# A change to a kernel

A Trainium2 kernel in raw Bass. Each change is traced through the code before it is run; then its result is given, and at the end why.

## The inputs

From the reference program:

~~~python
kernel_name = 'mk_lm_tower_d2_tok_ids1024_r4_09b19f'
~~~

The reference program's inputs, by name, type and shape:

~~~text
x: int32 [2, 1024]
L0_tok_W0: float32 [8000, 512]
L0_tok_W1: float32 [512, 256]
L0_attn_w_qkv: float32 [768, 256]
L0_attn_w_proj: float32 [256, 256]
L0_attn_b_proj: float32 [256]
L0_ffn_router_w: float32 [8, 256]
L0_ffn_router_b: float32 [8]
L0_ffn_gate_up_w: float32 [8, 512, 256]
L0_ffn_gate_up_b: float32 [8, 512]
L0_ffn_down_w: float32 [8, 256, 256]
L0_ffn_down_b: float32 [8, 256]
L1_attn_Wq: float32 [256, 256]
L1_attn_Wk: float32 [256, 256]
L1_attn_Wv: float32 [256, 256]
L1_attn_Wo: float32 [256, 256]
L1_ffn_w1: float32 [1024, 256]
L1_ffn_b1: float32 [1024]
L1_ffn_w2: float32 [256, 1024]
L1_ffn_b2: float32 [256]
~~~

## The kernel

This version passes the check below. Parts that the changes do not touch are left out, as marked.

~~~python
from contextlib import ExitStack
import concourse.bass as bass
from concourse import mybir
F32 = mybir.dt.float32
F32R = mybir.dt.float32r
BF16 = mybir.dt.bfloat16
I32 = mybir.dt.int32
U32 = mybir.dt.uint32
ALU = mybir.AluOpType
ACT = mybir.ActivationFunctionType
AX = mybir.AxisListType
P = 128
EPS = 1e-5
NEG = -1e30
CAP = 40.0
def lm_tower(nc, ids, W0, w1_tok, wqkv0, wproj0, bproj0, router_w, router_b, expert_w, gate_up_b,
# ... lines 17 to 19 left out
    D = out.shape[1]
    B = 2
    TB = NT // B
    T = TB * P
    KT = KD // P
    KC = D // P
    H, HD = 16, 16
    G = H // 4
    NG = B * G
    NE = router_w.shape[2]
    HC = w1.shape[1]
    QC = T // 512
    CW = 4 * HD
    KR = 6 * HD
    Q_PARTS, K_PARTS = (0, 0, 0, 1, 1, 2), (0, 1, 2, 0, 1, 0)
    STRIPS = [(qc, i, 512 - P * max(0, i - 4 * qc)) for qc in range(QC) for i in range(4 * qc + 4)]
    NC_ = T // 512
    NS = len(STRIPS)
    UNITS = [(m, pair) for m in range(NS) for pair in range(2)]
    NU = len(UNITS)
    LAST = {qc: max(m for m, s in enumerate(STRIPS) if s[0] == qc) for qc in range(QC)}
    scratch = nc.dram_tensor("qk_parts", (2, 2, 3, B * D, T), BF16, kind="Internal").ap()
    with ExitStack() as ctx:
        semaphores = []
        def sem(name):
            semaphores.append(ctx.enter_context(nc.semaphore(name)))
            return semaphores[-1]
# ... lines 47 to 49 left out
        def sb(name, shape, dt=F32, scope=ctx):
            return scope.enter_context(nc.sbuf_tensor(name, shape, dt))
        ps = ctx.enter_context(nc.psum_tensor("ps", [P, 8, 512], F32))
# ... lines 53 to 68 left out
        ident = sb("ident", [P, P])
        identb = sb("identb", [P, P], BF16)
        mask_qk = sb("mask_qk", [P, P], BF16)
# ... lines 72 to 89 left out
        def embed_phase():
            with ExitStack() as scope:
# ... lines 92 to 191 left out
                def _(pe):
                    pe.wait_ge(const_made, 1 + 9)
                    pe.wait_ge(w_in["tok"], 1 + 16)
                    with pe.Fori(0, B) as b:
                        for t in range(TB + 1):
                            if t < TB:
                                pe.wait_ge(gathered[t], 16 * (b + 1))
                                pe.wait_ge(rows_Tc, 1 + TB * b + max(t - 1, 0))
                                for k in range(KT):
                                    last = nc.tensor.transpose(ps[:, t % 2, k * P:(k + 1) * P],
                                                               rows[:, t, k * P:(k + 1) * P], ident[:])
                                last.then_inc(rows_T, 1)
                            if t >= 1:
                                pe.wait_ge(rows_Tc, 1 + TB * b + t)
                                pe.wait_ge(h_ready, 1 + TB * b + max(t - 2, 0))
                                for k in range(KT):
                                    last = nc.tensor.matmul(ps[:, 2 + (t - 1) % 2, 0:D],
# ... lines 209 to 212 left out
                    for n in range(len(W_BLOCKS) // 4):
                        if n >= 4:
                            pe.wait_ge(wT_lo, 1 + n - 3)
                        for i in range(4):
                            kind, r, c = W_BLOCKS[4 * n + i]
                            src = (sgn_w1 if kind == "w1" else sgn_w2)[:, r, c * P:(c + 1) * P]
                            last = nc.tensor.transpose(ps[:, 4 + n % 4, i * P:(i + 1) * P], src, ident[:])
# ... lines 220 to 263 left out
        def ln_tensor(pe, n):
            for c in range(NC_):
                pe.wait_ge(xn_done, 1 + TB * n + 4 * c + 4)
                for k in range(KC):
                    for i in range(4):
                        last = nc.tensor.transpose(ps[:, KC * c + k, i * P:(i + 1) * P],
# ... lines 270 to 276 left out
        def qkv_phase(layer, v_all):
            with ExitStack() as scope:
                xT = sb(f"xT{layer}", [P, KC, T], scope=scope)
                splits = sb(f"splits{layer}", [P, 2, 3, 512], BF16, scope=scope)
                rest = sb(f"rest{layer}", [P, 2, 512], scope=scope)
# ... lines 282 to 285 left out
                def _(dve):
                    with dve.Fori(0, B) as b:
# ... lines 288 to 290 left out
                        for u in range(NF):
# ... lines 292 to 298 left out
                            nc.vector.tensor_tensor(splits[:, u % 2, 2, :], rest[:, u % 2, :], splits[:, u % 2, 1, :],
                                                    ALU.subtract).then_inc(qk_lo, 1)
                @block.scalar
                def _(act):
                    with act.Fori(0, B) as b:
# ... lines 304 to 307 left out
                        for u in range(NF):
                            act.wait_ge(qk_ps, 1 + NF * m + u + 1)
                            act.wait_ge(qk_out[u % 2], 1 + 16 * (NF // 2 * m + u // 2))
                            nc.scalar.activation(splits[:, u % 2, 0, :], ps[:, 4 + u % 2, :], ACT.Copy,
                                                 scale=factor(u)).then_inc(qk_hi, 1)
                        for t in range(TB):
                            act.wait_ge(v_ps, 1 + TB * m + t + 1)
                            plain(act)
                            nc.scalar.activation(v_all[:, bass.ds(b * G, G), t, :],
# ... lines 317 to 319 left out
                def _(pe):
                    if layer == 0:
                        pe.wait_ge(w_in["qkv0"], 1 + 16)
                    else:
                        pe.wait_ge(w_in["rest"], 1 + 16 * 10)
                    with pe.Fori(0, B) as b:
# ... lines 326 to 330 left out
                        for u in range(NF):
                            qk, f, c = u // 4, u // 2 % 2, u % 2
                            pe.wait_ge(qk_r, 1 + NF * m + max(u - 1, 0))
                            for k in range(KC):
                                last = nc.tensor.matmul(ps[:, 4 + u % 2, :],
# ... lines 336 to 338 left out
                            last.then_inc(qk_ps, 1)
                        for t in range(TB):
                            pe.wait_ge(v_done, 1 + TB * m + max(t - 1, 0))
                            for k in range(KC):
                                last = nc.tensor.matmul(ps[:, 6 + t % 2, 0:D], xT[:, k, t * P:(t + 1) * P],
                                                        wqkv_sb[layer][:, k, 2 * D:3 * D],
                                                        start=(k == 0), stop=(k == KC - 1))
                            last.then_inc(v_ps, 1)
                @block.sync
                def _(sp):
                    with sp.Fori(0, B) as b:
                        m = b + B * layer
                        for u in range(NF):
                            qk, f, c = u // 4, u // 2 % 2, u % 2
                            sp.wait_ge(qk_lo, 1 + NF * m + u + 1)
                            dst = scratch[layer, qk, :, bass.ds(b * D + f * P, P), c * 512:(c + 1) * 512]
                            sp.dma_start(dst.rearrange("r p t -> p r t"),
                                         splits[:, u % 2, :, :]).then_inc(qk_out[u % 2], 16)
                    for x in range(2):
                        sp.wait_ge(qk_out[x], 1 + 16 * NF // 2 * B * (layer + 1))
                if layer == 0:
                    @block.gpsimd
                    def _(pool):
                        pool.wait_ge(w_in["rest"], 1 + 16 * 10)
                        with pool.Fori(0, B) as b:
                            pool.wait_ge(xn_done, 1 + TB * (b + 1))
                            for t in range(TB):
# ... lines 366 to 372 stand in the diff
            for qk, parts in ((0, Q_PARTS), (1, K_PARTS)):
                for r, part in enumerate(parts):
                    src = scratch[layer, qk, part, bass.ds(it * CW, CW), :]
                    sp.dma_start(stacks[r * HD:(r + 1) * HD, i, qk, :, :],
                                 src.rearrange("(j d) t -> d j t", d=HD)).then_inc(stack_in[layer][i], 16)
# ... lines 378 to 388 stand in the diff
            diag = i >= 4 * qc
            q0 = qc * 512 + 512 - cols
            last = nc.tensor.matmul(dst[:, 0:cols], stack[0:rows_, 1, j, i * P:(i + 1) * P],
                                    stack[0:rows_, 0, j, q0:q0 + cols], start=True, stop=not diag)
            if diag:
                last = nc.tensor.matmul(dst[:, 0:P], identb[:], mask_kq[:], start=False, stop=True)
            return last
        def pe_values(pe, n, m, bank, vg, probs, NP):
            qc, i, cols = STRIPS[m]
            if m == 0:
                pe.wait_ge(vg_ready, 1 + n + 1)
            if i == 0:
                pe.wait_ge(oT_done, 1 + QC * n + qc)
            for j in range(4):
                u = 2 * m + j // 2
                last = nc.tensor.matmul(ps[32 * j:32 * j + 32, bank, 512 - cols:512], vg[:, i, j, :],
                                        probs[:, u % NP, j % 2, 0:cols], start=(i == 0), stop=(m == LAST[qc]))
            last.then_inc(pv_done, 1)
        def act_sums(act, n, qc, bank, oT):
            act.wait_ge(pv_done, 1 + NS * n + LAST[qc] + 1)
            act.wait_ge(o_ps, 1 + QC * n + qc)
            nc.scalar.activation(oT[:], ps[:, bank, :], ACT.Copy).then_inc(oT_done, 1)
        def pe_token_major(pe, n, qc, bank, oT):
            pe.wait_ge(oT_done, 1 + QC * n + qc + 1)
            pe.wait_ge(attn_done, 1 + QC * n + qc)
            for i in range(4):
                last = nc.tensor.transpose(ps[:, bank, i * P:(i + 1) * P], oT[:, i * P:(i + 1) * P], ident[:])
            last.then_inc(o_ps, 1)
        def dve_norm(dve, layer, n, it, qc, bank, dsum, rden, attn):
            o = ps[:, bank, :].rearrange("p (i j c) -> p i j c", i=4, j=4)
            dve.wait_ge(o_ps, 1 + QC * n + qc + 1)
            nc.vector.tensor_scalar(dsum[:], o[:, :, :, HD], 1e-9 if layer == 0 else 0.0, None,
                                    ALU.add).then_inc(dsum_done, 1)
            dve.wait_ge(dsum_done, 1 + QC * n + qc + 1)
            nc.vector.reciprocal(rden[:], dsum[:]).then_inc(rden_done, 1)
            dve.wait_ge(rden_done, 1 + QC * n + qc + 1)
            nc.vector.tensor_tensor(
                attn[:, qc * 4:qc * 4 + 4, bass.ds(it * CW, CW)].rearrange("p i (j d) -> p i j d", j=4), o[:, :, :, 0:HD],
# ... lines 427 to 433 stand in the diff
        SQ = ["act" if u % 8 == 1 else "pool" for u in range(NU)]
        CAPPED = [u % 4 != 3 for u in range(NU)]
        def count(flags, u=NU - 1):
# ... lines 437 to 552 stand in the diff
            with ExitStack() as scope:
                attnT = sb(f"attnT{layer}", [P, 2, KC, 512], scope=scope)
                block = scope.enter_context(nc.Block())
                NQ = NT // 4
                @block.tensor
                def _(pe):
                    for n in range(NQ + 1):
                        if n < NQ:
                            for k in range(KC):
                                pe.wait_ge(at_done, 1 + KC * (NQ * layer + max(n - 1, 0)))
                                for i in range(4):
                                    b, t = n * 4 // TB, n * 4 % TB + i
                                    src = attn[:, t, b * D + k * P:b * D + (k + 1) * P]
                                    last = nc.tensor.transpose(ps[:, KC * (n % 2) + k, i * P:(i + 1) * P], src, ident[:])
                                last.then_inc(at_ps, 1)
                        if n >= 1:
                            pe.wait_ge(at_done, 1 + KC * (NQ * layer + n))
                            for i in range(4):
                                t = (n - 1) * 4 + i
                                pe.wait_ge(proj_done, 1 + NT * layer + max(t - 3, 0))
                                for k in range(KC):
                                    last = nc.tensor.matmul(ps[:, 4 + t % 4, 0:D],
                                                            attnT[:, (n - 1) % 2, k, i * P:(i + 1) * P],
                                                            wproj_sb[layer][:, k, :], start=(k == 0), stop=(k == KC - 1))
                                last.then_inc(proj_ps, 1)
# ... lines 578 to 586 left out
                def _(dve):
                    for t in range(NT):
                        dve.wait_ge(proj_ps, 1 + NT * layer + t + 1)
                        nc.vector.tensor_tensor(h[:, t, :], h[:, t, :], ps[:, 4 + t % 4, 0:D],
                                                ALU.add).then_inc(proj_done, 1)
        rw_split, r_ps, r_step, top_done, cw_exp, cw_done, cwT_ps, cwT_done, db_ps, db_done = (
            sem(n) for n in ("rw_split", "r_ps", "r_step", "top_done", "cw_exp", "cw_done", "cwT_ps", "cwT_done",
                             "db_ps", "db_done"))
        gu_ps, sig_done, up_done, g_done, ga_done, a_done, ah_done, al_done, dn_ps, dn_done = (
            sem(n) for n in ("gu_ps", "sig_done", "up_done", "g_done", "ga_done", "a_done", "ah_done", "al_done",
                             "dn_ps", "dn_done"))
        wh_done, wl_done = sem("wh_done"), sem("wl_done")
        ew_in = [sem("ew_in0"), sem("ew_in1")]
# ... lines 600 to 602 left out
        def products(dst, lhs, rhs, n_k, stop=True):
            terms = [(k, a, b) for k in range(n_k) for a, b in ((0, 0), (1, 0), (0, 1))]
            for n, (k, a, b) in enumerate(terms):
                last = nc.tensor.matmul(dst, lhs(a, k), rhs(b, k), start=(n == 0), stop=(n == len(terms) - 1))
            return last
        def experts_phase():
            with ExitStack() as scope:
# ... lines 610 to 655 left out
                def _(dve):
# ... lines 657 to 663 left out
                    def step(ins, k):
                        ins.then_inc(r_step, 1)
                        dve.wait_ge(r_step, 1 + k)
# ... lines 667 to 731 left out
                def _(act):
# ... lines 733 to 737 left out
                    with act.Fori(0, NE // 2) as e2:
                        for par in range(2):
                            e = 2 * e2 + par
                            act.wait_ge(ew_in[par], 1 + 16 * (e2 + 1))
                            act.wait_ge(dn_ps, 1 + 4 * NCH * e - (4 * NCH if par else 0))
                            nc.scalar.activation(w_hl[0][:, par, :], raw[:, par, :], ACT.Copy).then_inc(wh_done, 1)
                            for c in range(NCH):
                                for hc in range(2):
# ... lines 746 to 749 left out
                                    nc.scalar.activation(sig[:, hc, :], ps[:, 2 * hc, :], ACT.Sigmoid,
                                                         bias=sgb_sb[:, e, hc:hc + 1], scale=1.702).then_inc(sig_done, 1)
# ... lines 752 to 756 left out
                def _(pe):
                    with pe.Fori(0, B) as b:
# ... lines 759 to 766 left out
                    for t in range(NT + 1):
                        if t < NT:
                            pe.wait_ge(cwT_done, 1 + max(t - 1, 0))
                            nc.tensor.transpose(ps[0:NE, 5 + t % 2, 0:P], cw[:, t, :], ident[:]).then_inc(cwT_ps, 1)
# ... lines 771 to 776 left out
                    with pe.Fori(0, NE // 2) as e2:
                        for par in range(2):
                            e = 2 * e2 + par
                            pe.wait_ge(wh_done, 1 + e + 1)
                            pe.wait_ge(wl_done, 1 + 1 + e + 1)
                            for c in range(NCH + 1):
                                n = NCH * e + c
                                if c < NCH:
                                    for hc in range(2):
                                        pe.wait_ge(g_done, 1 + 2 * NCH * e + max(2 * c + hc - 1, 0))
                                        for gu in range(2):
                                            f = gu * 2 * P + hc * P
                                            last = products(ps[:, 2 * hc + gu, :],
                                                            lambda x, k: guw[x][:, par, k, f:f + P],
                                                            lambda x, k: x_hl[x][:, k, c * 512:(c + 1) * 512], KC)
                                        last.then_inc(gu_ps, 1)
                                if c >= 1:
                                    pe.wait_ge(al_done, 1 + 2 * n)
                                    for t in range(4):
                                        pe.wait_ge(dn_done, 1 + 4 * NCH * e + max(4 * (c - 2) + t + 1, 0))
                                        products(ps[:, 4 + t, 0:D],
                                                 lambda x, k: a_hl[x][:, (c - 1) % 2, k, t * P:(t + 1) * P],
                                                 lambda x, k: dnw[x][:, par, k, :], 2).then_inc(dn_ps, 1)
        MAXES = [(j, t, k0, min(512, (t + 1) * P - k0)) for t in range(TB) for j in range(4)
                 for k0 in range(0, (t + 1) * P, 512)]
        NM = len(MAXES)
        M_END = 19
        def maxes_after(u):
            return range(NM * min(u, M_END) // M_END, NM * min(u + 1, M_END) // M_END)
        am_ps, am_done, am_all, mT_ps, m_step, m_out = (
            sem(n) for n in ("am_ps", "am_done", "am_all", "mT_ps", "m_step", "m_out"))
# ... lines 808 to 816 stand in the diff
                mx1 = sb("mx1", [P, 4, TB], scope=scope)
                mx2 = sb("mx2", [P, 4, TB], scope=scope)
# ... lines 819 to 831 stand in the diff
                        sp.wait_ge(m_step, 1 + 4 * (n + 1))
                        for x in range(3):
                            sp.dma_start(stacks[KR + x:KR + x + 1, i, 0, :, :].rearrange("o j (t q) -> o (j t) q", q=P),
                                         m_parts[:, x, :]).then_inc(m_out, 16)
                    sp.wait_ge(ones_done, 1 + 1)
# ... lines 837 to 919 stand in the diff
                            dve.wait_ge(am_ps, 1 + NM * n + w + 1)
                            if w == 0:
                                dve.wait_ge(mT_ps, 1 + n)
# ... lines 923 to 929 stand in the diff
                        dve.wait_ge(mT_ps, 1 + n + 1)
                        dve.wait_ge(m_out, 1 + 48 * n)
                        src = ps[0:4 * TB, 7, 0:P]
                        nc.vector.tensor_scalar(m_parts[:, 0, :], src, -1.0, None, ALU.mult).then_inc(m_step, 1)
                        dve.wait_ge(m_step, 1 + 4 * n + 1)
                        nc.vector.scalar_tensor_tensor(m_rest[:], src, -1.0, m_parts[:, 0, :], ALU.mult,
                                                       ALU.subtract).then_inc(m_step, 1)
                        dve.wait_ge(m_step, 1 + 4 * n + 2)
                        nc.vector.tensor_copy(m_parts[:, 1, :], m_rest[:]).then_inc(m_step, 1)
                        dve.wait_ge(m_step, 1 + 4 * n + 3)
                        nc.vector.tensor_tensor(m_parts[:, 2, :], m_rest[:], m_parts[:, 1, :],
                                                ALU.subtract).then_inc(m_step, 1)
# ... lines 942 to 969 stand in the diff
        def mlp_phase():
            with ExitStack() as scope:
                x_hl = [sb(f"mlp_x{n}", [P, KC, T], F32R, scope=scope) for n in range(2)]
                hid = sb("hid", [P, 4, 512], scope=scope)
                hT = [sb(f"hT{n}", [P, 2, HC, 512], F32R, scope=scope) for n in range(2)]
                block = scope.enter_context(nc.Block())
                @block.vector
                def _(dve):
                    with dve.Fori(0, B) as b:
                        ln_vector(dve, b + 3 * B, b)
                        dve.wait_ge(hid_ps, 1 + HC * NC_ * b)
                        ln_low_parts(dve, b + 3 * B, lambda k, c: x_hl[0][:, k, c * 512:(c + 1) * 512],
                                     lambda k, c: x_hl[1][:, k, c * 512:(c + 1) * 512])
                        for c in range(NC_ + 1):
# ... lines 984 to 990 left out
                            if c >= 1:
                                for t in range(4):
# ... lines 993 to 995 left out
                                    nc.vector.tensor_tensor(h[:, w, :], h[:, w, :], ps[:, 6 + t % 2, 0:D],
                                                            ALU.add).then_inc(mo_done, 1)
                @block.gpsimd
                def _(pool):
                    with pool.Fori(0, B) as b:
                        pool.wait_ge(xn_done, 1 + TB * (b + 3 * B + 1))
                        for t in range(TB):
                            nc.gpsimd.tensor_tensor(h[:, b * TB + t, :], h[:, b * TB + t, :], b2_sb[:],
                                                    ALU.add).then_inc(b2_done, 1)
                @block.scalar
                def _(act):
                    with act.Fori(0, B) as b:
# ... lines 1008 to 1020 left out
                def _(pe):
                    with pe.Fori(0, B) as b:
# ... lines 1023 to 1066 left out
        for layer in range(2):
            with ExitStack() as scope:
                v_all = sb(f"v_all{layer}", [P, NG, TB, CW], scope=scope)
                stacks = sb(f"stacks{layer}", [P, 3 if layer else 2, 2, 4, T], BF16, scope=scope)
                attn = sb(f"attn{layer}", [P, TB, B * D], scope=scope)
# ... lines 1072 to 1081 left out
def kernel(**inputs):
# ... lines 1083 to 1086 left out
    D = 256
# ... lines 1088 to 1124 left out
~~~

## The check

Each version is built for the chip and then run in the instruction-level simulator with its race detector on. The run must end, and the outputs must be finite and agree with the reference within bounds. A version can fail by a data race, a semaphore race, a deadlock, NaN or inf, wrong values, a read of memory that it has not written, or a refusal by the build. The simulator fills memory that was never written with NaN and refuses most reads of bytes that still belong to an earlier tile.

## Change 1, to the kernel above

~~~diff
--- before.py
+++ after.py
@@ -366,7 +366,7 @@
                                 nc.gpsimd.tensor_tensor(h[:, b * TB + t, :], h[:, b * TB + t, :], bproj_sb[:],
                                                         ALU.add).then_inc(res_bias, 1)
         stack_in = [[sem(f"stack_in{n}{i}") for i in range(3)] for n in range(2)]
-        stack_free, vg_made, vg_ready, vg_free = sem("stack_free"), sem("vg_made"), sem("vg_ready"), sem("vg_free")
+        vg_made, vg_ready = sem("vg_made"), sem("vg_ready")
         pv_done, oT_done, o_ps, dsum_done, rden_done, attn_done = (
             sem(n) for n in ("pv_done", "oT_done", "o_ps", "dsum_done", "rden_done", "attn_done"))
         def load_stack(sp, layer, it, i, stacks):
@@ -378,11 +378,10 @@
         def make_vg(pool, layer, vg):
             nc.gpsimd.memset(vg[:], 0.0).then_inc(vg_made, 1)
             pool.wait_ge(vg_made, 1 + 2 * layer + 1)
-            nc.gpsimd.memset(vg[:, :, :, HD:HD + 1], 1.0).then_inc(vg_made, 1)
+            nc.gpsimd.memset(vg[:, :, :, :, HD:HD + 1], 1.0).then_inc(vg_made, 1)
             pool.wait_ge(vg_made, 1 + 2 * layer + 2)
-        def copy_values(pool, n, it, vg, v_all):
-            pool.wait_ge(vg_free, 1 + n)
-            nc.gpsimd.tensor_copy(vg[:, :, :, 0:HD],
+        def copy_values(it, i, vg, v_all):
+            nc.gpsimd.tensor_copy(vg[:, i, :, :, 0:HD],
                                   v_all[:, it, :, :].rearrange("p t (j d) -> p t j d", j=4)).then_inc(vg_ready, 1)
         def pe_scores(dst, stack, m, j, rows_):
             qc, i, cols = STRIPS[m]
@@ -427,7 +426,25 @@
                 rden[:].rearrange("p i (j o) -> p i j o", o=1).to_broadcast((P, 4, 4, HD)),
                 ALU.mult).then_inc(attn_done, 1)
         def turn(step, lag, after):
-            return [qc for qc in range(QC - 1) if step == 2 * LAST[qc] + 1 + lag + after]
+            return [qc for qc in range(QC) if step == 2 * LAST[qc] + 1 + lag + after]
+        def reach(n):
+            return 1 + (max(n, 0) if isinstance(n, int) else n)
+        def over_groups(eng, per, tail, step):
+            def rest(it, rnd, i, last):
+                for s in range(tail, NU):
+                    step(it, rnd, i, s)
+                for s in range(tail):
+                    if not last:
+                        step(it + 1, rnd + (i + 1) // per, (i + 1) % per, s)
+                    step(it, rnd, i, NU + s)
+            for s in range(tail):
+                step(0, 0, 0, s)
+            rounds = (NG - 2) // per
+            with eng.Fori(0, rounds) as rnd:
+                for i in range(per):
+                    rest(per * rnd + i, rnd, i, False)
+            for it in range(per * rounds, NG):
+                rest(it, it // per, it % per, it == NG - 1)
         sc_ps, cap_done, e_done, ln_done, mx_done = (
             sem(n) for n in ("sc_ps", "cap_done", "e_done", "ln_done", "mx_done"))
         sq_done = {e: sem(f"sq_{e}") for e in ("pool", "dve", "act")}
@@ -437,116 +454,114 @@
             return sum(1 for x in flags[:u + 1] if x)
         def softplus_attention(v_all, stacks, attn):
             LAG, NP, NX = 6, 6, 4
+            TAIL = LAG + 3
             with ExitStack() as scope:
                 probs = sb("soft_probs", [P, NP, 2, 512], scope=scope)
                 soft = sb("soft", [P, NX, 2, 512], scope=scope)
-                vg = sb("vg0", [P, TB, 4, 32], scope=scope)
+                vg = sb("vg0", [P, 2, TB, 4, 32], scope=scope)
                 oT = sb("oT0", [P, 512], scope=scope)
                 dsum = sb("dsum0", [P, 4, 4], scope=scope)
                 rden = sb("rden0", [P, 4, 4], scope=scope)
                 block = scope.enter_context(nc.Block())
                 @block.sync
                 def _(sp):
-                    with sp.Fori(0, NG // 2) as i2:
-                        for par in range(2):
-                            it = 2 * i2 + par
-                            sp.wait_ge(stack_free, 1 + it + 1)
-                            load_stack(sp, 0, it, par, stacks)
+                    for i in range(2):
+                        load_stack(sp, 0, i, i, stacks)
+                    with sp.Fori(0, NG // 2 - 1) as rnd:
+                        for i in range(2):
+                            sp.wait_ge(sc_ps, 1 + NU * (2 * rnd + i + 1))
+                            load_stack(sp, 0, 2 * rnd + i + 2, i, stacks)
                 @block.tensor
                 def _(pe):
-                    pe.sem_inc(stack_free, 2)
-                    with pe.Fori(0, NG // 2) as i2:
-                        for par in range(2):
-                            it = 2 * i2 + par
-                            pe.wait_ge(stack_in[0][par], 1 + 16 * 12 * (i2 + 1))
-                            for step in range(NU + LAG):
-                                if step < NU:
-                                    u = step
-                                    m, pair = UNITS[u]
-                                    pe.wait_ge(mx_done, 1 + NU * it + u + 1)
-                                    for jj in range(2):
-                                        last = pe_scores(ps[:, 2 * (u % 3) + jj, :], stacks[:, par], m,
-                                                         2 * pair + jj, KR)
-                                    last.then_inc(sc_ps, 1)
-                                v = step - LAG
-                                if v >= 0 and v % 2 == 1:
-                                    for e in ("pool", "dve", "act"):
-                                        if e in SQ[v - 1:v + 1]:
-                                            own = [x == e for x in SQ]
-                                            pe.wait_ge(sq_done[e], 1 + count(own) * it + count(own, v))
-                                    pe_values(pe, it, v // 2, 6, vg, probs, NP)
-                                for qc in turn(step, LAG, 2):
-                                    pe_token_major(pe, it, qc, 7, oT)
-                            pe_token_major(pe, it, QC - 1, 7, oT)
-                            pe.sem_inc(stack_free, 1)
-                            pe.sem_inc(vg_free, 1)
+                    def step(it, rnd, i, s):
+                        if s == 0:
+                            pe.wait_ge(stack_in[0][i], 1 + 16 * 12 * (rnd + 1))
+                        if s < NU:
+                            m, pair = UNITS[s]
+                            pe.wait_ge(mx_done, reach(NU * it + s - 2))
+                            for jj in range(2):
+                                last = pe_scores(ps[:, 2 * (s % 3) + jj, :], stacks[:, i], m, 2 * pair + jj, KR)
+                            last.then_inc(sc_ps, 1)
+                        v = s - LAG
+                        if 0 <= v < NU and v % 2 == 1:
+                            for e in ("pool", "dve", "act"):
+                                if e in SQ[v - 1:v + 1]:
+                                    own = [x == e for x in SQ]
+                                    pe.wait_ge(sq_done[e], 1 + count(own) * it + count(own, v))
+                            pe_values(pe, it, v // 2, 6, vg[:, i], probs, NP)
+                        for qc in turn(s, LAG, 2):
+                            pe_token_major(pe, it, qc, 7, oT)
+                    over_groups(pe, 2, TAIL, step)
                 @block.scalar
                 def _(act):
                     act.preload_act_table_set("natural_log_exp_and_others")
-                    with act.Fori(0, NG) as it:
-                        for u in range(NU):
-                            cols = STRIPS[UNITS[u][0]][2]
-                            x = soft[:, u % NX, :, 0:cols]
-                            if CAPPED[u]:
-                                act.wait_ge(cap_done, 1 + count(CAPPED) * it + count(CAPPED, u))
+                    def step(it, rnd, i, s):
+                        if s < NU:
+                            cols = STRIPS[UNITS[s][0]][2]
+                            x = soft[:, s % NX, :, 0:cols]
+                            if CAPPED[s]:
+                                act.wait_ge(cap_done, 1 + count(CAPPED) * it + count(CAPPED, s))
                             else:
-                                act.wait_ge(sc_ps, 1 + NU * it + u + 1)
-                                act.wait_ge(mx_done, 1 + 3 + NU * it + max(u - NX + 1, 0))
-                                nc.scalar.activation(x, ps[:, 2 * (u % 3):2 * (u % 3) + 2, 0:cols],
+                                act.wait_ge(sc_ps, 1 + NU * it + s + 1)
+                                act.wait_ge(mx_done, reach(NU * it + s - NX + 1))
+                                nc.scalar.activation(x, ps[:, 2 * (s % 3):2 * (s % 3) + 2, 0:cols],
                                                      ACT.Abs).then_inc(abs_done, 1)
                                 own = [not y for y in CAPPED]
-                                act.wait_ge(abs_done, 1 + count(own) * it + count(own, u))
-                            nc.scalar.activation(x, x, ACT.Exp, scale=1.0 if CAPPED[u] else -1.0).then_inc(e_done, 1)
-                            act.wait_ge(e_done, 1 + NU * it + u + 1)
+                                act.wait_ge(abs_done, 1 + count(own) * it + count(own, s))
+                            nc.scalar.activation(x, x, ACT.Exp, scale=1.0 if CAPPED[s] else -1.0).then_inc(e_done, 1)
+                            act.wait_ge(e_done, 1 + NU * it + s + 1)
                             nc.scalar.activation(x, x, ACT.Ln, bias=1.0).then_inc(ln_done, 1)
-                            if u >= 2 and SQ[u - 2] == "act":
-                                pr = probs[:, (u - 2) % NP, :, 0:STRIPS[UNITS[u - 2][0]][2]]
-                                act.wait_ge(mx_done, 1 + 3 + NU * it + u - 1)
-                                nc.scalar.activation(pr, pr, ACT.Square).then_inc(sq_done["act"], 1)
-                            for qc in turn(u, LAG, 0):
-                                act_sums(act, it, qc, 6, oT)
-                        act_sums(act, it, QC - 1, 6, oT)
+                        v = s - 2
+                        if 0 <= v < NU and SQ[v] == "act":
+                            pr = probs[:, v % NP, :, 0:STRIPS[UNITS[v][0]][2]]
+                            act.wait_ge(mx_done, 1 + NU * it + v + 1)
+                            nc.scalar.activation(pr, pr, ACT.Square).then_inc(sq_done["act"], 1)
+                        for qc in turn(s, LAG, 0):
+                            act_sums(act, it, qc, 6, oT)
+                    over_groups(act, 1, TAIL, step)
                 @block.vector
                 def _(dve):
-                    dve.sem_inc(mx_done, 3)
-                    with dve.Fori(0, NG) as it:
-                        for u in range(NU + 1):
-                            if u < NU and CAPPED[u]:
-                                cols = STRIPS[UNITS[u][0]][2]
-                                dve.wait_ge(sc_ps, 1 + NU * it + u + 1)
-                                dve.wait_ge(mx_done, 1 + 3 + NU * it + max(u - NX + 1, 0))
-                                nc.vector.tensor_scalar(soft[:, u % NX, :, 0:cols],
-                                                        ps[:, 2 * (u % 3):2 * (u % 3) + 2, 0:cols],
-                                                        CAP, None, ALU.min).then_inc(cap_done, 1)
-                            if u >= 1:
-                                v = u - 1
-                                cols = STRIPS[UNITS[v][0]][2]
-                                pr = probs[:, v % NP, :, 0:cols]
-                                sc = ps[:, 2 * (v % 3):2 * (v % 3) + 2, 0:cols]
-                                x = soft[:, v % NX, :, 0:cols]
-                                dve.wait_ge(ln_done, 1 + NU * it + v + 1)
-                                dve.wait_ge(pv_done, 1 + NS * it + max(v // 2 - NP // 2 + 1, 0))
-                                if CAPPED[v]:
-                                    nc.vector.tensor_tensor(pr, sc, x, ALU.max).then_inc(mx_done, 1)
-                                else:
-                                    nc.vector.scalar_tensor_tensor(pr, sc, 0.0, x, ALU.max,
-                                                                   ALU.add).then_inc(mx_done, 1)
-                                if SQ[v] == "dve":
-                                    dve.wait_ge(mx_done, 1 + 3 + NU * it + v + 1)
-                                    nc.vector.tensor_tensor(pr, pr, pr, ALU.mult).then_inc(sq_done["dve"], 1)
-                            for qc in turn(u, LAG, 3):
-                                dve_norm(dve, 0, it, it, qc, 7, dsum, rden, attn)
-                        dve_norm(dve, 0, it, it, QC - 1, 7, dsum, rden, attn)
+                    def step(it, rnd, i, s):
+                        if s < NU and CAPPED[s]:
+                            cols = STRIPS[UNITS[s][0]][2]
+                            dve.wait_ge(sc_ps, 1 + NU * it + s + 1)
+                            dve.wait_ge(mx_done, reach(NU * it + s - NX + 1))
+                            nc.vector.tensor_scalar(soft[:, s % NX, :, 0:cols],
+                                                    ps[:, 2 * (s % 3):2 * (s % 3) + 2, 0:cols],
+                                                    CAP, None, ALU.min).then_inc(cap_done, 1)
+                        v = s - 1
+                        if 0 <= v < NU:
+                            cols = STRIPS[UNITS[v][0]][2]
+                            pr = probs[:, v % NP, :, 0:cols]
+                            sc = ps[:, 2 * (v % 3):2 * (v % 3) + 2, 0:cols]
+                            x = soft[:, v % NX, :, 0:cols]
+                            dve.wait_ge(ln_done, 1 + NU * it + v + 1)
+                            dve.wait_ge(pv_done, reach(NS * it + v // 2 - NP // 2 + 1))
+                            if CAPPED[v]:
+                                nc.vector.tensor_tensor(pr, sc, x, ALU.max).then_inc(mx_done, 1)
+                            else:
+                                nc.vector.scalar_tensor_tensor(pr, sc, 0.0, x, ALU.max,
+                                                               ALU.add).then_inc(mx_done, 1)
+                            if SQ[v] == "dve":
+                                dve.wait_ge(mx_done, 1 + NU * it + v + 1)
+                                nc.vector.tensor_tensor(pr, pr, pr, ALU.mult).then_inc(sq_done["dve"], 1)
+                        for qc in turn(s, LAG, 3):
+                            dve_norm(dve, 0, it, it, qc, 7, dsum, rden, attn)
+                    over_groups(dve, 1, TAIL + 1, step)
                 @block.gpsimd
                 def _(pool):
                     make_vg(pool, 0, vg)
-                    with pool.Fori(0, NG) as it:
-                        copy_values(pool, it, it, vg, v_all)
-                        for v in range(NU):
-                            if SQ[v] == "pool":
-                                pr = probs[:, v % NP, :, 0:STRIPS[UNITS[v][0]][2]]
-                                pool.wait_ge(mx_done, 1 + 3 + NU * it + v + 1)
-                                nc.gpsimd.tensor_tensor(pr, pr, pr, ALU.mult).then_inc(sq_done["pool"], 1)
+                    for i in range(2):
+                        copy_values(i, i, vg, v_all)
+                    def step(it, rnd, i, s):
+                        if s < NU and SQ[s] == "pool":
+                            pr = probs[:, s % NP, :, 0:STRIPS[UNITS[s][0]][2]]
+                            pool.wait_ge(mx_done, 1 + NU * it + s + 1)
+                            nc.gpsimd.tensor_tensor(pr, pr, pr, ALU.mult).then_inc(sq_done["pool"], 1)
+                        if s == NU + LAG and not (isinstance(it, int) and it >= NG - 2):
+                            pool.wait_ge(pv_done, 1 + NS * (it + 1))
+                            copy_values(it + 2, i, vg, v_all)
+                    over_groups(pool, 2, TAIL, step)
         abs_done = sem("abs_done")
         at_ps, at_done, proj_ps, proj_done = sem("at_ps"), sem("at_done"), sem("proj_ps"), sem("proj_done")
         def proj_phase(layer, attn):
@@ -808,9 +823,10 @@
         sb_ps, p_done, ones_done = sem("sb_ps"), sem("p_done"), sem("ones_done")
         def softmax_attention(v_all, stacks, attn):
             LAG, NP = 4, 6
+            TAIL = LAG + 3
             with ExitStack() as scope:
                 probs = sb("probs", [P, NP, 2, 512], scope=scope)
-                vg = sb("vg1", [P, TB, 4, 32], scope=scope)
+                vg = sb("vg1", [P, 3, TB, 4, 32], scope=scope)
                 oT = sb("oT1", [P, 512], scope=scope)
                 dsum = sb("dsum1", [P, 4, 4], scope=scope)
                 rden = sb("rden1", [P, 4, 4], scope=scope)
@@ -819,13 +835,8 @@
                 m_rest = sb("m_rest", [4 * TB, P], scope=scope)
                 m_parts = sb("m_parts", [4 * TB, 3, P], BF16, scope=scope)
                 block = scope.enter_context(nc.Block())
-                def triples(eng, body):
-                    full = (NG - 1) // 3
-                    with eng.Fori(0, full) as i3:
-                        for i in range(3):
-                            body(3 * i3 + i, i3, i)
-                    for it in range(3 * full, NG):
-                        body(it, it // 3, it % 3)
+                def last(it):
+                    return isinstance(it, int) and it == NG - 1
                 @block.sync
                 def _(sp):
                     def send_maxima(n, i):
@@ -837,83 +848,74 @@
                     for i in range(3):
                         load_stack(sp, 1, i, i, stacks)
                     send_maxima(0, 0)
-                    for it in range(NG - 3):
+                    for it in range(NG - 1):
                         send_maxima(it + 1, (it + 1) % 3)
-                        sp.wait_ge(stack_free, 1 + 2 + NG + it + 1)
-                        load_stack(sp, 1, it + 3, it % 3, stacks)
-                    for it in range(NG - 3, NG - 1):
-                        send_maxima(it + 1, (it + 1) % 3)
-                def pe_maxes(pe, n, i, units):
-                    for w in units:
-                        j, t, k0, keys = MAXES[w]
-                        diag = k0 + keys == (t + 1) * P
-                        pe.wait_ge(am_done, 1 + NM * n + w + 1)
-                        bank = 4 + w % 2
-                        last = nc.tensor.matmul(ps[:, bank, 0:keys], stacks[0:KR, i, 0, j, t * P:(t + 1) * P],
-                                                stacks[0:KR, i, 1, j, k0:k0 + keys], start=True, stop=not diag)
-                        if diag:
-                            last = nc.tensor.matmul(ps[:, bank, keys - P:keys], identb[:], mask_qk[:],
-                                                    start=False, stop=True)
-                        last.then_inc(am_ps, 1)
-                def pe_max_rows(pe, n, outputs):
-                    pe.wait_ge(am_all, 1 + n + 1)
-                    pe.wait_ge(attn_done, 1 + outputs)
-                    nc.tensor.transpose(ps[0:4 * TB, 7, 0:P], mx1[:].rearrange("p j t -> p (j t)"),
-                                        ident[:]).then_inc(mT_ps, 1)
+                        if it + 3 < NG:
+                            sp.wait_ge(sb_ps, 1 + NU * (it + 1))
+                            load_stack(sp, 1, it + 3, it % 3, stacks)
                 @block.tensor
                 def _(pe):
+                    def maxes(n, i, units):
+                        for w in units:
+                            j, t, k0, keys = MAXES[w]
+                            diag = k0 + keys == (t + 1) * P
+                            pe.wait_ge(am_done, reach(NM * n + w - 1))
+                            bank = 4 + w % 2
+                            scores = nc.tensor.matmul(ps[:, bank, 0:keys], stacks[0:KR, i, 0, j, t * P:(t + 1) * P],
+                                                      stacks[0:KR, i, 1, j, k0:k0 + keys], start=True, stop=not diag)
+                            if diag:
+                                scores = nc.tensor.matmul(ps[:, bank, keys - P:keys], identb[:], mask_qk[:],
+                                                          start=False, stop=True)
+                            scores.then_inc(am_ps, 1)
+                    def max_rows(n):
+                        pe.wait_ge(am_all, 1 + n + 1)
+                        pe.wait_ge(attn_done, 1 + QC * NG + (QC * n - 1 if not isinstance(n, int) or n else 0))
+                        nc.tensor.transpose(ps[0:4 * TB, 7, 0:P], mx1[:].rearrange("p j t -> p (j t)"),
+                                            ident[:]).then_inc(mT_ps, 1)
                     pe.wait_ge(stack_in[1][0], 1 + 16 * 12)
-                    pe_maxes(pe, 0, 0, range(NM))
-                    pe_max_rows(pe, 0, QC * NG)
-                    def group(it, i3, i):
+                    maxes(0, 0, range(NM))
+                    max_rows(0)
+                    def step(it, rnd, i, s):
                         n = NG + it
-                        last_group = isinstance(it, int) and it == NG - 1
-                        pe.wait_ge(m_out, 1 + 48 * (it + 1))
-                        for step in range(NU + LAG):
-                            if step < NU:
-                                u = step
-                                m, pair = UNITS[u]
-                                pe.wait_ge(p_done, 1 + NU * it + u + 1)
-                                for jj in range(2):
-                                    last = pe_scores(ps[:, 2 * (u % 2) + jj, :], stacks[:, i], m,
-                                                     2 * pair + jj, KR + 3)
-                                last.then_inc(sb_ps, 1)
-                                if not last_group:
-                                    if u == 0:
-                                        pe.wait_ge(stack_in[1][(i + 1) % 3], 1 + 16 * 12 * (i3 + 1 + (i == 2)))
-                                    pe_maxes(pe, it + 1, (i + 1) % 3, maxes_after(u))
-                            v = step - LAG
-                            if v >= 0 and v % 2 == 1:
-                                pe.wait_ge(p_done, 1 + 2 + NU * it + v + 1)
-                                pe_values(pe, n, v // 2, 6, vg, probs, NP)
-                            for qc in turn(step, LAG, 2):
-                                pe_token_major(pe, n, qc, 7, oT)
-                            if step == M_END + 1 and not last_group:
-                                pe_max_rows(pe, it + 1, QC * n + 1)
-                        if not last_group:
-                            pe.wait_ge(m_step, 1 + 4 * (it + 2))
-                        pe_token_major(pe, n, QC - 1, 7, oT)
-                        pe.sem_inc(stack_free, 1)
-                        pe.sem_inc(vg_free, 1)
-                    triples(pe, group)
+                        if s == 0:
+                            pe.wait_ge(m_out, 1 + 48 * (it + 1))
+                        if s < NU:
+                            m, pair = UNITS[s]
+                            pe.wait_ge(p_done, reach(NU * it + s - 1))
+                            for jj in range(2):
+                                scores = pe_scores(ps[:, 2 * (s % 2) + jj, :], stacks[:, i], m, 2 * pair + jj, KR + 3)
+                            scores.then_inc(sb_ps, 1)
+                            if not last(it):
+                                if s == 0:
+                                    pe.wait_ge(stack_in[1][(i + 1) % 3], 1 + 16 * 12 * (rnd + (i + 1) // 3 + 1))
+                                maxes(it + 1, (i + 1) % 3, maxes_after(s))
+                        v = s - LAG
+                        if 0 <= v < NU and v % 2 == 1:
+                            pe.wait_ge(p_done, 1 + NU * it + v + 1)
+                            pe_values(pe, n, v // 2, 6, vg[:, i], probs, NP)
+                        for qc in turn(s, LAG, 2):
+                            if qc == QC - 1 and not last(it):
+                                pe.wait_ge(m_step, 1 + 4 * (it + 2))
+                            pe_token_major(pe, n, qc, 7, oT)
+                        if s == M_END + 1 and not last(it):
+                            max_rows(it + 1)
+                    over_groups(pe, 3, TAIL, step)
                 @block.scalar
                 def _(act):
-                    act.sem_inc(p_done, 2)
-                    with act.Fori(0, NG) as it:
+                    def step(it, rnd, i, s):
                         n = NG + it
-                        for u in range(NU):
-                            cols = STRIPS[UNITS[u][0]][2]
-                            act.wait_ge(sb_ps, 1 + NU * it + u + 1)
-                            act.wait_ge(pv_done, 1 + NS * n + max(u // 2 - NP // 2 + 1, 0))
-                            nc.scalar.activation(probs[:, u % NP, :, 0:cols],
-                                                 ps[:, 2 * (u % 2):2 * (u % 2) + 2, 0:cols],
+                        if s < NU:
+                            cols = STRIPS[UNITS[s][0]][2]
+                            act.wait_ge(sb_ps, 1 + NU * it + s + 1)
+                            act.wait_ge(pv_done, 1 + NS * n + s // 2 - NP // 2 + 1)
+                            nc.scalar.activation(probs[:, s % NP, :, 0:cols],
+                                                 ps[:, 2 * (s % 2):2 * (s % 2) + 2, 0:cols],
                                                  ACT.Exp).then_inc(p_done, 1)
-                            for qc in turn(u, LAG, 0):
-                                act_sums(act, n, qc, 6, oT)
-                        act_sums(act, n, QC - 1, 6, oT)
+                        for qc in turn(s, LAG, 0):
+                            act_sums(act, n, qc, 6, oT)
+                    over_groups(act, 1, TAIL, step)
                 @block.vector
                 def _(dve):
-                    dve.sem_inc(am_done, 2)
                     def maxes(n, units):
                         for w in units:
                             j, t, k0, keys = MAXES[w]
@@ -923,7 +925,7 @@
                             dst = (mx2 if k0 else mx1)[:, j, t:t + 1]
                             nc.vector.reduce_max(dst, ps[:, 4 + w % 2, 0:keys], AX.X).then_inc(am_done, 1)
                     def join(n):
-                        dve.wait_ge(am_done, 1 + 2 + NM * (n + 1))
+                        dve.wait_ge(am_done, 1 + NM * (n + 1))
                         nc.vector.tensor_tensor(mx1[:, :, 4:TB], mx1[:, :, 4:TB], mx2[:, :, 4:TB],
                                                 ALU.max).then_inc(am_all, 1)
                     def parts(n):
@@ -942,28 +944,25 @@
                     maxes(0, range(NM))
                     join(0)
                     parts(0)
-                    def group(it, more):
+                    def step(it, rnd, i, s):
                         n = NG + it
-                        for u in range(NU):
-                            if more:
-                                maxes(it + 1, maxes_after(u))
-                            for qc in turn(u, LAG, 3):
-                                dve_norm(dve, 1, n, it, qc, 7, dsum, rden, attn)
-                            if more and u == M_END:
+                        if s < NU and not last(it):
+                            maxes(it + 1, maxes_after(s))
+                            if s == M_END:
                                 join(it + 1)
-                            if more and u == M_END + 1:
+                            if s == M_END + 1:
                                 parts(it + 1)
-                        dve_norm(dve, 1, n, it, QC - 1, 7, dsum, rden, attn)
-                    with dve.Fori(0, NG - 1) as it:
-                        group(it, True)
-                    group(NG - 1, False)
+                        for qc in turn(s, LAG, 3):
+                            dve_norm(dve, 1, n, it, qc, 7, dsum, rden, attn)
+                    over_groups(dve, 1, TAIL + 1, step)
                 @block.gpsimd
                 def _(pool):
                     nc.gpsimd.memset(stacks[KR:KR + 3, :, 1, :, :], 1.0).then_inc(ones_done, 1)
                     pool.wait_ge(ones_done, 1 + 1)
                     make_vg(pool, 1, vg)
-                    with pool.Fori(0, NG) as it:
-                        copy_values(pool, NG + it, it, vg, v_all)
+                    for it in range(NG):
+                        pool.wait_ge(pv_done, 1 + NS * (NG + max(it - 2, 0)))
+                        copy_values(it, it % 3, vg, v_all)
         hid_ps, hid_f, hid_hi, hid_lo, mo_ps, mo_done, b2_done, stored = (
             sem(n) for n in ("hid_ps", "hid_f", "hid_hi", "hid_lo", "mo_ps", "mo_done", "b2_done", "stored"))
         HB_ = (0, 1, 4, 5)
~~~

### Trace

1. Hunks in order.
 - Semaphores `stack_free` and `vg_free` go.
 - `make_vg` and `copy_values` address a new slot axis of `vg`.
 - `turn` covers every qc. `reach` and `over_groups` are new.
 - Layer 0: `vg0` has 2 slots; all five engine streams are rewritten; the `mx_done` preset of 3 goes.
 - Layer 1: `vg1` has 3 slots; `triples` goes; the presets of 2 on `p_done` and `am_done` go; bank 7 is still shared by the transposed maxima and the token-major output.

2. Sizes. The name and `M_END = 19` point to T = 1024, taken here: TB = 8, QC = 2, NG = 8. STRIPS has 4 + 8 entries, so NS = 12, NU = 24, LAST = {0: 3, 1: 11}. MAXES gives 16 + 32, so NM = 48. Every semaphore of the changed phases appears to rest at 1.

3. `over_groups`, per = 2: rounds = (8-2)//2 = 3, so the loop covers it 0..5, then 6 and 7 in Python. With i = 1 the successor is `step(it + 1, rnd + 1, 0, s)`: right. Group 6 calls `step(7, 3, 1, s)`. Per = 3: rounds = 2; group 6 has rnd 2, i 0; group 7 has rnd 2, i 1. Per = 1 needs no slot. Each group sees s = 0..NU+tail-1 exactly once, group 7 included.

4. Do the tails reach the late work? Layer 0 LAG 6: sums at 13 and 29, token-major at 15 and 31, norm at 16 and 32. PE and ACT run to 32, DVE to 33. Layer 1 LAG 4: 11/27, 13/29, 14/30; PE and ACT run to 30, DVE to 31. All are reached.

5. Can a register form of `reach` go negative? Inside the loop, it = 0 runs only with s >= tail. Layer 0 PE: s-2 >= 7. DVE: s >= 10, so v//2-2 >= 2. Layer 1 PE: s-1 >= 6. For s < tail with it = 0, `it` is the int 0 and `max(n, 0)` applies. Layer 1 ACT has no clamp, but `NS * n` begins at 96.

6. Dropped presets. Old `1 + NU*it + u + 1` with 3 extra equals `reach(NU*it + s - 2)` without them. Old `am_done` w+1 with 2 extra equals w-1; `join` drops its 2. `p_done`: u+1 becomes s-1 for scores, and `1 + 2 + ... v + 1` becomes `1 + ... v + 1` for values. All agree.

7. Layer 0 group boundary, mx order. DVE runs step(it+1,0), then step(it,24), which does v = 23, then step(it+1,1), which does v = 0 of the next group. The `mx_done` count stays in unit order. PE step(it+1,0) needs mx of it through v = 21, made at DVE step(it,22). Step(it+1,2) needs v = 23, made after DVE's cap at step(it+1,0), which needs only score 0. No cycle there.

8. Slots over the boundary. NU is divisible by 3, 6 and 4, so banks, probs and soft continue their rotation. Probs slot 0 of the next group last held v = 18, m = 9. DVE waits for pv count 12(it+1)-2, which includes m = 9. Soft slot 0 last held unit 20; the wait is mx count 24(it+1)-3, which includes 20.

9. Deadlock at the DVE wait for values? DVE step(it+1,7), v = 6, needs m = 0 of it+1. PE issues that at s = 7, behind `oT_done, 1 + QC * n + qc` = all sums of it. ACT does those sums at step(it,29), after step(it+1,5). They need m = 11 of it, which PE issues at step(it,29), also after its step(it+1,5). Units up to 5 of it+1 need no pv of it+1: v = 4 gives +0, v = 5 gives +0. PE score 7 needs mx through v = 4. The chain ends.

10. Bank 6 and oT. `pe_values` at i == 0 waits for the ACT copy of the previous qc. `act_sums` waits `o_ps, 1 + QC * n + qc` before overwriting oT. Token-major of it at step(it,31) waits `attn_done` 2it+1, given by norm qc 0 at DVE step(it,16). Norm qc 1 follows at step(it,32). These counts order bank 6, oT and bank 7 without the old group end.

11. `vg0`. Pool copies 0 and 1, then at s == 30 waits `pv_done, 1 + NS * (it + 1)` and writes group it+2 into slot i, whose only reader was group it. Copies total 2 + 6 = 8; it = 6 and 7 are skipped. Can Pool hang? Before this it squares v = 6 of it+1, which needs mx v = 6 and thus pv m = 0 of it+1. That needs `vg_ready` for it+1, given at step(it-1,30) or in the prologue. No cycle.

12. Layer 0 stacks. SP loads 0 and 1, then waits for `sc_ps` of all scores of 2rnd+i before reloading that slot. A PE matmul finishes in program order, as the Trainium skill's TensorE page states, so the count covers every reader. `stack_in` is awaited at 192·(rnd+1), the full count of that slot's loads, and the next load can start only after the consuming scores: partial DMA increments cannot satisfy an earlier wait.

13. Layer 1 stacks. SP at it sends maxima it+1, waits for all scores of it through `sb_ps`, loads it+3. Maxes of group it ran earlier, within it-1. The load is awaited at step(it+2,0): i = 2 gives rnd + 1 + 1, correct. The maxima rows of slot (it+1)%3 were last read by scores of it-2, earlier on PE than `max_rows(it+1)`, on which `m_step` depends.

14. Bank 7 in layer 1. `max_rows(it+1)` at s = 20 waits attn_done 1 + 16 + 2(it+1) - 1, meaning norm qc 0 of it; the previous group's qc 1 norm is included in the count. DVE `parts` reads the bank at its s = 20. Token-major qc 1 at 29 waits `m_step, 1 + 4 * (it + 2)`, all four steps. For it = 0, `m_out` at step(0,0) covers parts(0). The last group makes no maxima and no such wait.

15. Layer 1 boundary. ACT s = 2 of it+1 needs m = 10 (PE step(it,25)), s = 4 needs m = 11 (step(it,27), after step(it+1,3)), s = 6 needs m = 0 of it+1 (PE s = 5). That last needs the sums of it, which ACT does at step(it,27), before its s = 4. Scores at s = 5 need exps through 3. No cycle. DVE maxes of it+2 wait `mT_ps`, which protects mx1.

16. `vg1`. Copy it waits pv count 12(8 + it - 2), which ends group it-3, the last reader of slot it%3. `vg_ready` reaches 8 in layer 0, so layer 1 continues at n = 8.

17. Operands. `copy_values` keeps three free dims, int slot. The memset of ones now has free dims 2 (or 3), 8, 4, 1, equal to a single step of 32; the SBUF page gives a 4-D layout, so four fit. Every lane value is written by the full memset first. Growth is 4 KiB in layer 0 and 8 KiB in layer 1; the total cannot be formed from the printed lines.

18. Weighing. No fault was found. The riskiest new access is group it+1's writing of bank 6, oT and bank 7 while group it drains; `pe.wait_ge(oT_done, 1 + QC * n + qc)`, the `o_ps` wait in `act_sums`, the `attn_done` wait before each token-major and, in layer 1, the `m_step` wait before the last token-major order it. Space for `vg1` remains unproven. The forecast is a pass.

Verdict before the run: it passes the check (chance of passing: 83 in 100).

### Result

The version passed the check.

## Why change 1 passed

A near version deadlocked:

~~~text
DeadlockException: Deadlock detected!
simulate(): machine quiescent with 40 timeline(s) still parked — deadlock:
  core 0 I-8705: parked on SemWait { wait: SyncWait { sync_type: semaphore, id: 158, ant_name: Some("attn_done"), wait_mode: sem_ge_imm, wait_value: Some(31), wait_reg: None }, receive_overhead_ns: 29 }
  core 0 I-9023: parked on SemWait { wait: SyncWait { sync_type: semaphore, id: 202, ant_name: Some("sb_ps"), wait_mode: sem_ge_imm, wait_value: Some(184), wait_reg: None }, receive_overhead_ns: 4 }
  core 0 I-9377: parked on SemWait { wait: SyncWait { sync_type: semaphore, id: 196, ant_name: Some("am_ps"), wait_mode: sem_ge_reg, wait_value:
~~~

From that version to this one:

~~~diff
--- before.py
+++ after.py
@@ -440,5 +440,5 @@
             for s in range(tail):
                 step(0, 0, 0, s)
-            rounds = (NG - 1) // per
+            rounds = (NG - 2) // per
             with eng.Fori(0, rounds) as rnd:
                 for i in range(per):
~~~

The easiest place to break was the head of the last group. Layer 1 tells it apart only through `return isinstance(it, int) and it == NG - 1`, which is false for a loop register.

The rule comes from the code: the successor `it + 1` issued inside `Fori` must stay below NG - 1. `rounds = (NG - 2) // per` gives 6 rounds for per = 1 at NG = 8. Registers then reach group 6, and Python issues the head of group 7 with an int.

The near version's `(NG - 1) // per` gives 7 there. For per = 2 and 3 both forms give 3 and 2, so PE is unchanged. The layer 1 DVE enters `step(7, ...)` by register and runs `maxes(it + 1, maxes_after(s))` for a group 8. Its first `am_ps` wait is 1 + 48·8 + 1 = 386, while PE brings 385 at most: the parked `sem_ge_reg` wait, likely I-9377, whose value is cut off.

DVE thus never reaches group 6's last norm. `attn_done` stays at 30 and PE parks on 31 in group 7's first token-major. That is after score 13 (`sb_ps` 183), so ACT parks on 184.

On a chip. No chip run of this version is shown, and a pass in the simulator leaves that open.

The trace in hindsight. The forecast was right. The decisive place is step 3, which works out rounds for per = 2 and 3 but passes over the third case with "Per = 1 needs no slot". That is true, yet the int test in `last` also matters there: 6 rounds, registers to group 6, group 7 by int. Step 14 states "The last group makes no maxima" without tying it to that count on DVE. So the line that decides the near version was not weighed for per = 1, the factor of the DVE.

Step 2 took T = 1024 by assumption, since NT's line is left out. The parked values 31 and 184 fit its NG = 8 and NU = 24. The pass closes step 18's doubt about space for `vg1` as far as the build goes.

To carry over. Where a software-pipelined loop issues the next trip's head and the last trip is recognised only by a Python int test, compute for each engine's unroll factor the largest index that reaches the body as a register, and check that the special trip is never among them.
